# A change to a kernel

A Trainium2 kernel in raw Bass. Each change is traced through the code before it is run; then its result is given, and at the end why.

## The inputs

From the reference program:

~~~python
kernel_name = 'mk_gnn_resnorm_d4_gnn_r16_b4ee9a'
~~~

The reference program's inputs, by name, type and shape:

~~~text
x: float32 [6250, 128]
src: int32 [200000]
dst: int32 [200000]
edge_attr_3: float32 [200000, 3]
edge_weight1: float32 [200000, 1]
L0_gnn_t_emb: float32 [128]
L0_gnn_g1: float32 [128]
L0_gnn_bn1: float32 [128]
L0_gnn_W1: float32 [128, 128]
L0_gnn_b1: float32 [128]
L0_gnn_Wt1: float32 [128, 128]
L0_gnn_bt1: float32 [128]
L0_gnn_g2: float32 [128]
L0_gnn_bn2: float32 [128]
L0_gnn_W2: float32 [128, 128]
L0_gnn_b2: float32 [128]
L0_gnn_Wt2: float32 [128, 128]
L0_gnn_bt2: float32 [128]
L1_gnn_W: float32 [128, 128]
L1_gnn_att_src: float32 [4, 32]
L1_gnn_att_dst: float32 [4, 32]
L1_gnn_bias: float32 [128]
L2_gnn_Wq: float32 [128, 128]
L2_gnn_bq: float32 [128]
L2_gnn_Wk: float32 [128, 128]
L2_gnn_bk: float32 [128]
L2_gnn_Wv: float32 [128, 128]
L2_gnn_bv: float32 [128]
L2_gnn_We1: float32 [128, 1]
L2_gnn_be1: float32 [128]
L2_gnn_We2: float32 [8, 128]
L2_gnn_be2: float32 [8]
L2_gnn_Wo: float32 [128, 128]
L2_gnn_bo: float32 [128]
L2_gnn_ln_g: float32 [128]
L2_gnn_ln_b: float32 [128]
L3_gnn_W_msg: float32 [256, 128]
L3_gnn_b_msg: float32 [128]
L3_gnn_W_upd: float32 [256, 128]
L3_gnn_b_upd: float32 [128]
~~~

## The kernel

This version passes the check below. Parts that the changes do not touch are left out, as marked.

~~~python
import itertools
import math
from contextlib import ExitStack
import concourse.bass as bass
from concourse import mybir
F32 = mybir.dt.float32
BF16 = mybir.dt.bfloat16
I32 = mybir.dt.int32
ALU = mybir.AluOpType
ACT = mybir.ActivationFunctionType
AX = mybir.AxisListType
P = 128
N = 6250
C = 128
# ... lines 15 to 19 left out
BC = 7
NCH = NB // BC
# ... lines 22 to 27 left out
H1, D1 = 4, 32
H2, D2 = 8, 16
A1 = C + H1
# ... lines 31 to 47 left out
SIDE = 8
# ... lines 49 to 60 left out
assert NB % BC == 0 and 0 < LAST <= EC and EC % (2 * BODY) == 0 and T % P == 0
# ... lines 62 to 73 left out
class Link:
    def __init__(self, sem):
        self.sem, self.base, self.n, self.turn, self.per = sem, 0, 0, 0, 0
    def loop(self, turn, per):
        self.base += self.n
        self.turn, self.per, self.n = turn, per, 0
    def end(self, turns):
        assert self.n == self.per, (self.n, self.per)
        self.base += turns * self.per
        self.turn, self.per, self.n = 0, 0, 0
# ... lines 84 to 89 left out
def allocate(nc, ctx, a, out):
# ... lines 91 to 101 left out
    k.sem = phase_sem
# ... lines 103 to 109 left out
    k.tab_a_dram = dram("tab_a", (NP, H1))
# ... lines 111 to 118 left out
    k.ident = sb("ident", [P, P])
# ... lines 120 to 137 left out
    k.nodev = sb("nodev", [P, NB, 2 * H1])
    k.asrc = sb("asrc", [P, NB, H1])
    k.wide = k.acc[:, 0:BODY * 2 * C].rearrange("p (m c) -> p m c", c=2 * C)
    k.maxa = sb("maxa", [P, NB * H1])
# ... lines 142 to 147 left out
    room = sb("room", [P, sum(sizes)])
    ends = [sum(sizes[:m + 1]) for m in range(4)]
    k.gat = room[:, 0:ends[0]].rearrange("p (m c) -> p m c", c=A2)
    k.oneh = room[:, ends[0]:ends[1]].rearrange("p (m c) -> p m c", c=P)
    k.hot_t = room[:, ends[1]:ends[2]].rearrange("p (m c) -> p m c", c=G * P)
    k.wk = room[:, ends[2]:ends[3]]
    k.chunk_room = room
    k.tmp = sb("tmp", [P, 256])
    k.offs = sb("offs", [P, NB1])
    k.st = sb("st", [P, BC, 16])
    k.psum_pair = [ctx.enter_context(nc.psum_tensor(f"banks{i}", [P, 1024], F32))[:, :] for i in range(4)]
    k.psum = [k.psum_pair[i // 2][:, i % 2 * 512:(i % 2 + 1) * 512] for i in range(8)]
# ... lines 160 to 184 left out
    k.cell_src = room[:, 0:Q // 2].bitcast(BF16)
    spots = [room[:, Q // 2 + m * HOT:Q // 2 + (m + 1) * HOT] for m in range(3)]
# ... lines 187 to 196 left out
    k.message_strips = k.strips[2:4] + [room[:, 0:HALF_NP]]
# ... lines 198 to 208 left out
def load_phase(nc, k):
# ... lines 210 to 212 left out
    link = Link(k.sem("const_step"))
    pattern = k.h[:, :, :].rearrange("p b c -> p (b c)")
    with nc.Block() as block:
        @block.sync
        def _(sp):
# ... lines 218 to 223 left out
            def load_rows(dst, src, lo, up):
                load(dst[lo:up, :], src[lo * EC:up * EC].rearrange("(p c) -> p c", c=EC))
# ... lines 226 to 247 left out
        def _(act):
            act.wait_ge(filled, 2)
            half = TD // 2
            rows = k.by_src_dram.rearrange("(p s r) f -> p s (r f)", p=P, s=2)
            for s in range(2):
                act.dma_start(rows[:, s, :], pattern[:, 0:half * 4]).then_inc(zero_done, 16)
            rows = k.by_dst_dram.rearrange("(p s r) f -> p s (r f)", p=P, s=2)
            for s in range(2):
                act.dma_start(rows[:, s, :], pattern[:, half * 4:half * 6]).then_inc(zero_done, 16)
            act.wait_ge(zero_done, 64)
        @block.gpsimd
        def _(pool):
            pool.iota(k.ramp_i[:, :], pattern=[[1, P]], base=0, channel_multiplier=0).then_inc(iotas, 1)
            pool.iota(k.idx[:, 0:NG], pattern=[[1, NG]], base=0, channel_multiplier=0).then_inc(iotas, 1)
            pool.iota(k.row_i[:, :], pattern=[[1, 1]], base=0, channel_multiplier=1).then_inc(iotas, 1)
        @block.vector
        def _(dve):
            half = TD // 2
            dve.memset(k.raw_s[96:EP, :], NP).then_inc(padded, 1)
            dve.memset(k.raw_d[96:EP, :], NP).then_inc(padded, 1)
            dve.memset(k.w_f[96:EP, :], 0.0).then_inc(padded, 1)
            link(dve, dve.memset(pattern[:, 0:half * 6], 0.0))
            p4 = pattern[:, 0:half * 4].rearrange("p (r f) -> p r f", f=4)
            p2 = pattern[:, half * 4:half * 6].rearrange("p (r f) -> p r f", f=2)
            dve.memset(p4[:, :, 1:2], PAD).then_inc(filled, 1)
            dve.memset(p2[:, :, 1:2], PAD).then_inc(filled, 1)
            dve.memset(k.ones[:, :], 1.0)
            dve.wait_ge(iotas, 3)
            dve.tensor_copy(k.loc[:, 0:NG], k.idx[:, 0:NG])
            link(dve, dve.tensor_copy(k.ramp[:, :], k.ramp_i[:, :]))
            link(dve, dve.tensor_copy(k.row[:, :], k.row_i[:, :]))
            dve.tensor_scalar(k.ident[:, :], k.ramp[:, :], k.row[:, 0:1], None, ALU.is_equal)
            dve.tensor_scalar(k.ident_bf[:, :], k.ramp[:, :], k.row[:, 0:1], None, ALU.is_equal)
            dve.tensor_scalar(k.lower[:, :], k.ramp[:, :], k.row[:, 0:1], None, ALU.is_lt)
            dve.tensor_copy(k.ramp_pair[:, :, 0], k.ramp[:, :])
            dve.tensor_copy(k.ramp_pair[:, :, 1], k.ramp[:, :])
            dve.tensor_scalar(k.below[:, :], k.ramp[:, :], k.row[:, 0:1], None, ALU.is_gt)
            dve.tensor_scalar(k.upto[:, :], k.ramp[:, :], k.row[:, 0:1], None, ALU.is_ge).then_inc(k.const, 1)
def fields_phase(nc, k):
    link = Link(k.sem("field_step"))
    with nc.Block() as block:
        @block.vector
        def _(dve):
            dve.tensor_copy(k.src_rec[:, :, 2], k.w_f)
            dve.memset(k.src_rec[:, :, 3], 0.0)
            link(dve, dve.tensor_scalar(k.shifted, k.raw_d, 7, None, ALU.arith_shift_right))
            dve.tensor_copy(k.dhi_bf, k.shifted)
            link(dve, dve.tensor_copy(k.dhi, k.shifted))
            link(dve, dve.tensor_scalar(k.shifted, k.raw_d, P - 1, None, ALU.bitwise_and))
            dve.tensor_copy(k.dlo_bf, k.shifted)
            link(dve, dve.tensor_scalar(k.mask, k.dhi, float(NB), PAD, ALU.is_ge, ALU.mult))
            link(dve, dve.tensor_tensor(k.dst_rec[:, :, 1], k.shifted, k.mask, ALU.add))
            dve.tensor_scalar(k.src_rec[:, :, 0], k.raw_d, float(NP - 1), None, ALU.min)
            dve.tensor_scalar(k.dst_rec[:, :, 0], k.raw_s, float(NP - 1), None, ALU.min)
            link(dve, dve.tensor_scalar(k.shifted, k.raw_s, 7, None, ALU.arith_shift_right))
            link(dve, dve.tensor_copy(k.shi_bf, k.shifted))
            link(dve, dve.tensor_scalar(k.shifted, k.raw_s, P - 1, None, ALU.bitwise_and))
            link(dve, dve.tensor_scalar(k.mask, k.shi_bf, float(NB), PAD, ALU.is_ge, ALU.mult))
            dve.tensor_tensor(k.src_rec[:, :, 1], k.shifted, k.mask, ALU.add)
            dve.tensor_scalar(k.shi64_bf, k.shi_bf, 64.0, None, ALU.mult)
            dve.scalar_tensor_tensor(k.cell_key, k.shi_bf, 64.0, k.dhi, ALU.mult, ALU.add)
# ... lines 309 to 317 left out
def count_phase(nc, k):
    made, taken, zeroed, summed, drained, turned, rounded, ended, compared, tabled = (k.sem("count_" + n) for n in (
        "made", "taken", "zeroed", "summed", "drained", "turned", "rounded", "ended", "compared", "tabled"))
    tallied, dst_summed, dst_rounded, dst_compared, dst_tabled = (k.sem("count_" + n) for n in (
        "tallied", "dst_summed", "dst_rounded", "dst_compared", "dst_tabled"))
    link = Link(k.sem("count_step"))
# ... lines 324 to 335 left out
    end, total = k.st[0:NB, 0, 3:4], k.st[0:NB1, 0, 4:5]
# ... lines 337 to 340 left out
    groups_i, groups = k.tmp[0:NB1, 64:64 + NB1].bitcast(I32), k.tmp[0:NB1, 128:128 + NB1]
    before, shift = k.tmp[0:NB1, 192:192 + NB1], k.cell_shift[0:NB1, :]
    count, base = k.cell_count[0:NB1, :], k.cell_base[0:NB1, :]
    with nc.Block() as block:
        @block.vector
        def _(dve):
# ... lines 347 to 357 left out
            with dve.Fori(1, TURNS // 2) as i:
# ... lines 359 to 361 left out
            dve.wait_ge(turned, 1)
            dve.tensor_copy(k.deg[:, :], degrees[:, 0:NB])
            link(dve, dve.tensor_copy(count, cells))
            dve.sem_inc(tallied, 1)
# ... lines 366 to 378 left out
            link(dve, dve.tensor_tensor_scan(before, groups, k.zeros[0:NB1, 0:NB1], 0.0, ALU.add, ALU.add))
            link(dve, dve.tensor_tensor(before, before, groups, ALU.subtract))
            link(dve, dve.scalar_tensor_tensor(shift, before, float(GE), sums[0:NB1, 64:64 + NB1], ALU.mult, ALU.add))
            dve.wait_ge(ended, 1)
            link(dve, dve.tensor_scalar(first, prefix[0:NB1, 0:1], float(GE), None, ALU.mult))
            link(dve, dve.tensor_copy(end, prefix[0:NB, 1:2]))
            link(dve, dve.tensor_scalar(base, base, first, None, ALU.add))
            dve.tensor_tensor(shift, shift, base, ALU.subtract)
            dve.tensor_scalar(past, k.loc[0:NB, 0:NG], end, None, ALU.is_ge).then_inc(compared, 1)
            link(dve, dve.tensor_copy(dst_end, prefix[0:NB, 2:3]))
            dve.tensor_scalar(dst_past, k.loc[0:NB, 0:NG], dst_end, None, ALU.is_ge).then_inc(dst_compared, 1)
            for which, done, bank in (("src", tabled, 4), ("dst", dst_tabled, 6)):
# ... lines 391 to 393 left out
                dve.tensor_scalar(table[0:1, 0:512], k.psum[bank][0:1, 0:512], float(NB - 1), None, ALU.min)
                dve.tensor_scalar(table[0:1, 512:NG], k.psum[bank + 1][0:1, 0:NG - 512], float(NB - 1), None, ALU.min)
        @block.tensor
        def _(pe):
            pe.wait_ge(zeroed, 1)
            pe.matmul(counts, none[:, 0:NB1], none[:, 0:BOTH], start=True, stop=False, skip_group_check=True)
            with pe.Fori(0, TURNS // 2) as i:
# ... lines 401 to 409 left out
            pe.transpose(cells, by_to[:, 0:NB1], k.ident[0:NB1, 0:NB1])
            pe.transpose(degrees, by_to[:, NB1:BOTH], k.ident[0:NB1, 0:NB1]).then_inc(turned, 1)
# ... lines 412 to 430 left out
class Stream:
    def __init__(self, k):
        self.k = k
        self.made, self.turned, self.turn_copied, self.spread, self.ranked, self.added, self.table_copied, \
            self.looked, self.picked, self.slotted = (k.sem("stream_" + n) for n in (
                "made", "turned", "turn_copied", "spread", "ranked", "added", "table_copied", "looked", "picked",
                "slotted"))
        self.link = Link(k.sem("stream_step"))
        self.shifted = k.sem("stream_shifted")
        size = NB1 * 8
        room = k.chunk_room
        hots = [room[:, m * size:(m + 1) * size].bitcast(BF16).rearrange("p (o c i) -> p o c i", o=8, i=2)
                for m in range(4)]
        self.hot_s, self.hot_d = hots[0:2], hots[2:4]
        room = room[:, 4 * size:]
        self.turn_sb = [room[0:NB1, m * 512:(m + 1) * 512] for m in range(2)]
        room = room[:, 1024:]
        self.tables = [room[0:NB1, m * P:m * P + 2 * NB1] for m in range(4)]
        room = room[:, 4 * P:]
        self.matches = [room[:, m * P:(m + 1) * P] for m in range(4)]
        room = room[:, 4 * P:]
        self.chosen = [room[:, m * 64:m * 64 + NB1] for m in range(8)]
        room = room[:, 8 * 64:]
        take = lambda m: room[:, m * 32:(m + 1) * 32].rearrange("p (s t) -> p s t", s=2)
# ... lines 455 to 462 left out
    def vector(self, dve):
        k, link = self.k, self.link
# ... lines 465 to 468 left out
        def body(i, r, first, last, count=None):
# ... lines 470 to 506 left out
        with dve.Fori(1, TURNS // 2 - 1) as i:
            link.loop(i - 1, 10)
            body(i * 2, 0, False, False)
            body(i * 2 + 1, 1, False, False)
        link.end(TURNS // 2 - 2)
        body(TURNS - 2, 0, False, False)
        body(TURNS - 1, 1, False, True)
    def tensor(self, pe):
        k = self.k
        pe.matmul(self.table, k.ident[0:NB1, 0:NB1], k.cell_base[0:NB1, :], start=True, stop=False,
                  skip_group_check=True).then_inc(self.added, 1)
        def turn(i, r, g, first):
# ... lines 519 to 523 left out
            last.then_inc(self.turned, 1)
# ... lines 525 to 559 left out
        with pe.Fori(1, TURNS // 2 - 1) as i:
# ... lines 561 to 564 left out
    def scalar(self, act):
        k = self.k
        def copy_turn(i, g, first):
            act.wait_ge(self.turned, i * 4 + g + 1)
# ... lines 569 to 583 left out
        with act.Fori(1, TURNS - 1) as i:
            body(i, False, False)
        body(TURNS - 1, False, True)
class Incidence:
    def __init__(self, nc, k):
        self.nc, self.k = nc, k
        self.spanned, self.placed, self.split, self.chosen, self.used, self.addressed, self.numbered = (
            k.sem("incidence_" + n) for n in ("spanned", "placed", "split", "chosen", "used", "addressed", "numbered"))
        self.link = Link(k.sem("incidence_step"))
# ... lines 593 to 609 left out
        self.number, self.valid, self.last, self.value, self.first, self.apart = (
            acc[:, m * 32:m * 32 + QJ] for m in range(6))
        acc = acc[:, 192:]
        self.low, self.up, self.scale, self.spare_i, self.spare, self.spare_1, self.back, self.sign, self.stride, \
            self.start, self.sixteenth, self.place = (acc[:, m:m + 1] for m in range(12))
        self.place_i = acc[:, 12:13].bitcast(I32)
        self.low, self.up, self.scale = self.low[0:NB, :], self.up[0:NB, :], self.scale[0:NB, :]
        self.spare_i = self.spare_i.bitcast(I32)
    def vector(self, dve):
        k, link = self.k, self.link
# ... lines 620 to 641 left out
        link(dve, dve.tensor_copy(self.up, table[:, 0, NB - 1:NB]))
        dve.wait_ge(self.numbered, 2)
        link(dve, dve.tensor_copy(self.of_row, self.of_row.bitcast(I32)))
        for m in range(8):
            numbers = self.of_row[:, m * QC:(m + 1) * QC]
            link(dve, dve.tensor_scalar(self.past, numbers, self.up, None, ALU.is_ge))
# ... lines 648 to 660 left out
        dve.sem_inc(self.split, 1)
        for b, (j, n) in enumerate(self.loads):
# ... lines 663 to 672 left out
            dve.sem_inc(self.used, 1)
# ... lines 674 to 698 left out
    def tensor(self, pe):
# ... lines 700 to 704 left out
        for b, (j, n) in enumerate(self.loads):
            if b >= 8:
                pe.wait_ge(self.used, b - 7)
# ... lines 708 to 724 left out
class Scatter:
# ... lines 726 to 732 left out
    def gpsimd(self, pool, lo, up, slotted=None, extra=None):
        for t in range(lo, up):
            if slotted and t % ROUND_COLUMNS == 0:
                pool.wait_ge(slotted, t // ROUND_COLUMNS + 1)
            if extra and t == lo + 4 * ROUND_COLUMNS:
                extra(pool)
            turn, r = divmod((t - lo) // HALF, self.SETS)
            if (t - lo) % HALF == 0 and turn:
# ... lines 741 to 744 left out
        for r in range(self.SETS):
            pool.wait_ge(self.scattered[r], ((up - lo) // HALF - r + self.SETS - 1) // self.SETS * HALF * 16)
def rank_phase(nc, k):
    turned = k.sem("we2_turned")
    scatter, head, stream, incidence = Scatter(k, "src"), Scatter(k, "dst"), Stream(k), Incidence(nc, k)
    with nc.Block() as block:
        @block.gpsimd
        def _(pool):
            incidence.gpsimd(pool)
            scatter.gpsimd(pool, 0, EC, slotted=stream.slotted)
            head.gpsimd(pool, 0, HEAD)
        @block.sync
        def _(sp):
            incidence.sync(sp)
        @block.scalar
        def _(act):
            stream.scalar(act)
        @block.tensor
        def _(pe):
            pe.transpose(k.psum[7][:, 0:H2], k.we2[:, :], k.ident[0:H2, 0:H2]).then_inc(turned, 1)
            stream.tensor(pe)
            pe.wait_ge(stream.slotted, TURNS)
            incidence.tensor(pe)
        @block.vector
        def _(dve):
            dve.wait_ge(turned, 1)
            dve.tensor_copy(k.we2t[:, :], k.psum[7][:, 0:H2])
            stream.vector(dve)
            incidence.vector(dve)
def second_scatter_phase(nc, k):
    scatter = Scatter(k, "dst")
    loaded, turned, copied, rowed, halved, sined, taken = (k.sem("cut_" + s) for s in (
        "loaded", "turned", "copied", "rowed", "halved", "sined", "taken"))
# ... lines 778 to 784 left out
    link = Link(k.sem("cut_step"))
# ... lines 786 to 795 left out
    both = T // (2 * SIDE)
    def store(eng, c, j, s):
        _, places = nc.values_load_multi_w_load_instructions(
            k.addr_row[c][:, bass.ds(j * SUB + s * SIDE, SIDE)],
            engines=[(mybir.EngineType.SP, mybir.EngineType.Activation)[c]], min_val=0, max_val=NB * NP + 31,
            skip_runtime_bounds_check_because="cell addresses are made from block numbers below NB")
        for m, place in enumerate(places):
# ... lines 803 to 805 left out
    with nc.Block() as block:
        @block.gpsimd
        def _(pool):
            def cell_rows(pool):
                pool.wait_ge(rowed, 32 * (T // P))
                for j in range(QJ):
                    pool.indirect_dma_start(
                        k.cell_rows[:, j, :], None, k.inc_rows_dram,
                        bass.IndirectOffsetOnAxis(k.inc_col[:, j:j + 1], axis=0)).then_inc(gathered, 16)
            scatter.gpsimd(pool, HEAD, EC, extra=cell_rows)
        @block.sync
        def _(sp):
            sp.dma_start(rec, k.by_src_dram.rearrange("(p t) f -> p t f", p=P)[:, 0:T, :]).then_inc(loaded, 16)
            for m in range(T // P):
                sp.wait_ge(copied, m + 1)
# ... lines 821 to 838 left out
            with sp.Fori(0, both - 1) as j:
# ... lines 840 to 843 left out
            with sp.Fori(both - 1, CELL_TURNS) as j:
# ... lines 845 to 856 left out
        def _(pe):
            pe.wait_ge(loaded, 16)
            for m in range(T // P):
                if m >= 2:
                    pe.wait_ge(copied, m - 1)
                for u, f in enumerate((0, 1, 2)):
                    last = pe.transpose(k.psum[m % 2][:, u * P:(u + 1) * P], rec[:, m * P:(m + 1) * P, f], k.ident[:, :])
                last.then_inc(turned, 1)
            pe.wait_ge(copied, T // P)
            for b, (j, n) in enumerate(rounds):
# ... lines 867 to 869 left out
                for u in range(n):
                    last = pe.matmul(flag[:, u * P:(u + 1) * P],
                                     k.inc_flag[:, j + u:j + u + 1].to_broadcast([P, P]), k.ident[:, :],
                                     start=True, stop=True)
                if j + n == QJ:
                    last = pe.matmul(flag[:, n * P:(n + 1) * P],
                                     k.inc_flag[:, QJ:QJ + 1].to_broadcast([P, P]), k.ident[:, :],
# ... lines 877 to 880 left out
                for u in range(n):
                    pe.matmul(to[:, u * P:(u + 1) * P], k.cell_rows[:, j + u, 0:P], k.ident[:, :], start=True, stop=False)
                    last = pe.matmul(to[:, u * P:(u + 1) * P], k.inc_neg[:, j + u:j + u + 1].to_broadcast([P, P]),
                                     k.ident[:, :], start=False, stop=True)
                last.then_inc(mapped, 1)
                for u in range(n):
                    last = pe.matmul(frm[:, u * P:(u + 1) * P], k.cell_rows[:, j + u, P:2 * P], k.ident[:, :],
# ... lines 888 to 916 left out
            with pe.Fori(1, both) as j:
                body(j, False, True)
            with pe.Fori(both, CELL_TURNS) as j:
                body(j, False, False)
        @block.scalar
        def _(act):
# ... lines 923 to 925 left out
            for b, (j, n) in enumerate(rounds):
                for m, out in enumerate((k.cell_flag, k.cell_dst, k.cell_src)):
# ... lines 928 to 942 left out
            def body(j, first, units, kept_units):
                for s in range(2):
# ... lines 945 to 947 left out
                    before = (j, 0) if s else (j - 1, 1)
                    if first and not s:
                        continue
                    if kept_units[s]:
                        for b in range(U):
                            keep_bias(before[0], before[1] * U + b)
                    store(act, 1, *before)
            act.wait_ge(addressed, 48)
            body(0, True, True, (False, True))
            with act.Fori(1, both) as j:
                body(j, False, True, (True, True))
            body(both, False, False, (True, False))
            with act.Fori(both + 1, CELL_TURNS) as j:
# ... lines 961 to 963 left out
        def _(dve):
            dve.wait_ge(loaded, 16)
            for m in range(T // P):
                dve.wait_ge(turned, m + 1)
                if m >= 4:
                    dve.wait_ge(rowed, 32 * (m - 3))
                dve.tensor_copy(rows[m % 4], k.psum[m % 2][:, 0:3 * P]).then_inc(copied, 1)
# ... lines 971 to 982 left out
            dve.wait_ge(copied, T // P)
            dve.sem_inc(taken, 1)
# ... lines 985 to 990 left out
            def collect(j, s, first):
                for m in range(SIDE):
                    if m % 4 == 0:
                        dve.wait_ge(grown, j * 4 + s * 2 + m // 4 + 1)
                    for c in range(2):
# ... lines 996 to 999 left out
                        before = k.ones[:, :] if first and m == 0 else k.cells[:, c * SIDE + (m - 1) % SIDE, :]
                        dve.scalar_tensor_tensor(
                            k.cells[:, c * SIDE + m, :], before,
# ... lines 1003 to 1009 left out
            with dve.Fori(1, CELL_TURNS) as j:
# ... lines 1011 to 1023 left out
def prepare_phase(nc, k):
    turned, copied, summed, spread, plus_one, rooted = (k.sem("prep_" + n) for n in (
        "turned", "copied", "summed", "spread", "plus_one", "rooted"))
    link = Link(k.sem("prep_step"))
# ... lines 1028 to 1030 left out
    with nc.Block() as block:
        @block.sync
        def _(sp):
            sp.dma_start(k.x[:, 0:NB - 1, :], k.a["x"][0:(NB - 1) * P, :].rearrange("(b p) c -> p b c", p=P))\
                .then_inc(x_loaded, 16)
            sp.dma_start(k.bias_dram, k.big[:, :]).then_inc(spilled, 16)
            sp.wait_ge(x_clear, 1)
            sp.dma_start(k.x[0:REM, NB - 1, :], k.a["x"][(NB - 1) * P:N, :]).then_inc(x_loaded, 16)
            sp.wait_ge(x_loaded, 32)
            sp.wait_ge(spilled, 16)
        @block.tensor
        def _(pe):
            for m, n in enumerate(turn):
                last = pe.transpose(k.psum[0][:, m * C:(m + 1) * C], k.w[n][:, :], k.ident[:, :])
            last.then_inc(turned, 1)
            pe.wait_ge(spread, 1)
            pe.matmul(k.psum[2][:, 0:C], temb_rep, k.w["L0_gnn_Wt1"][:, :], start=True, stop=True)
            pe.matmul(k.psum[2][:, C:2 * C], temb_rep, k.w["L0_gnn_Wt2"][:, :], start=True, stop=True)\
                .then_inc(summed, 1)
        @block.scalar
        def _(act):
            act.wait_ge(plus_one, 1)
            act.activation(k.dinv[:, :], k.dinv[:, :], ACT.Sqrt).then_inc(rooted, 1)
        @block.vector
        def _(dve):
            dve.memset(k.x[:, NB - 1, :], 0.0).then_inc(x_clear, 1)
            dve.tensor_scalar(k.dinv[:, :], k.deg[:, :], 1.0, None, ALU.add).then_inc(plus_one, 1)
            dve.tensor_scalar(temb_rep, k.ones[:, :], k.temb[:, 0:1], None, ALU.mult).then_inc(spread, 1)
            dve.wait_ge(turned, 1)
            for m, n in enumerate(turn):
                dve.tensor_copy(k.w[n][:, :], k.psum[0][:, m * C:(m + 1) * C])
            dve.wait_ge(rooted, 1)
            link(dve, dve.reciprocal(k.dinv[:, :], k.dinv[:, :]))
            dve.wait_ge(summed, 1)
            for m, (b, bt) in enumerate((("L0_gnn_b1", "L0_gnn_bt1"), ("L0_gnn_b2", "L0_gnn_bt2"))):
                link(dve, dve.tensor_tensor(k.v[b][:, :], k.v[b][:, :], k.v[bt][:, :], ALU.add))
                link(dve, dve.tensor_tensor(k.v[b][:, :], k.v[b][:, :], k.psum[2][:, m * C:(m + 1) * C],
                                            ALU.add))
# ... lines 1069 to 1075 left out
        def _(sp):
            sp.dma_start(rec, source.rearrange("(p t) f -> p t f", p=P)[:, 0:T, :]).then_inc(loaded, 16)
            if which == "dst":
                sp.dma_start(k.big[:, :], k.bias_dram).then_inc(k.restored, 16)
            else:
                sp.wait_ge(k.restored, 16)
        @block.vector
        def _(dve):
            dve.wait_ge(loaded, 16)
            dve.tensor_copy(k.idx[:, 0:T], rec[:, :, 0])
            dve.tensor_copy(k.loc[:, 0:T], rec[:, :, 1])
            dve.memset(k.loc[:, T:T + G], PAD)
def pass_phase(nc, k, name, which, table, row, kind):
    n = name + "_"
    hot, turned, copied, looked, scored, weighed, ready, ready_too, matched, reduced, added = (
        k.sem(n + s) for s in ("hot", "turned", "copied", "looked", "scored", "weighed", "ready",
# ... lines 1092 to 1094 left out
    link = Link(k.sem(n + "step"))
# ... lines 1096 to 1105 left out
    looks = {"gat": 2 * H1, "logit": C}.get(kind, 0)
# ... lines 1107 to 1112 left out
    diag = k.acc[:, 0:MAX_RING * G * H1 * P].rearrange("p (s t h c) -> p s t h c", s=MAX_RING, t=G, h=H1)
    peaks = k.wk[:, 0:2 * H1].rearrange("p (s h) -> p s h", s=2)
    sums = k.wk[:, 0:G * H1].rearrange("p (t h) -> p t h", h=H1)
    z = k.wk[:, G * H1:3 * G * H1].rearrange("p (s t h) -> p s t h", s=2, h=H1)
# ... lines 1117 to 1120 left out
        _, values = nc.values_load_multi_w_load_instructions(
            blocks[0:1, bass.ds(at, count)], engines=[eng.engine], min_val=0, max_val=NB - 1,
            skip_runtime_bounds_check_because="the table holds block numbers clamped to the last block")
# ... lines 1124 to 1127 left out
    def turns(eng, stages, reads=None):
# ... lines 1129 to 1133 left out
        with eng.Fori(1, IT) as i:
# ... lines 1135 to 1155 left out
    used = {"logit": scored}.get(kind, matched)
    with nc.Block() as block:
# ... lines 1158 to 1162 left out
        if from_lists:
            @block.sync
            def _(sp):
                for q in range(QUARTERS):
                    load_quarter(sp, 0, q)
                with sp.Fori(1, IT) as i:
                    for q in range(QUARTERS):
                        sp.wait_ge(matched, i * GB + (q + 1) * (QUARTER // G) - GB)
                        load_quarter(sp, i, q)
        if keeps:
            rows, lo, up = keeps
            @block.sync
            def _(sp):
                with sp.Fori(0, IT) as i:
                    for q in range(QUARTERS):
                        for m in range(q * QUARTER, (q + 1) * QUARTER):
                            sp.wait_ge(k.gathered[m], i * 16 + base + 16)
                        columns = bass.ds((i * BODY + q * QUARTER) * (up - lo), QUARTER * (up - lo))
                        sp.dma_start(rows[:, columns].rearrange("p (m c) -> p m c", c=up - lo),
                                     far[:, q * QUARTER:(q + 1) * QUARTER, lo:up]).then_inc(kept[q], 16)
                for q in range(QUARTERS):
                    sp.wait_ge(kept[q], IT * 16)
        @block.gpsimd
        def _(pool):
# ... lines 1187 to 1197 left out
            for first in range(0, T, QUARTER):
                if first >= BODY:
                    pool.wait_ge(used, (first - BODY + QUARTER) // G)
                    if keeps:
                        pool.wait_ge(kept[first % BODY // QUARTER], first // BODY * 16)
                    pool.sem_inc(k.passed, 1)
# ... lines 1204 to 1208 left out
        def _(act):
            def turn_hot(g, i, j):
                act.wait_ge(turned, g + 1)
                act.activation(k.hot_t[:, j % 2, :], tb[j % 2][:, 0:G * P], ACT.Copy).then_inc(copied, 1)
# ... lines 1213 to 1220 left out
            def diagonals(g, i, j):
                arrived(act, i, j)
                wait(act, matched, g + 1 - MAX_RING)
                for t in range(G):
                    for hd in range(H1):
                        if (t, hd) != (G - 1, H1 - 1):
                            last = act.activation(diag[:, j % MAX_RING, t, hd, :], k.ident[:, :], ACT.Copy,
# ... lines 1228 to 1236 left out
        def _(pe):
            def turn(g, i, j):
                pe.wait_ge(hot, g + 1)
                wait(pe, copied, g - 1)
                for t in range(G):
                    last = pe.transpose(tb[j % 2][:, t * P:(t + 1) * P], k.oneh[:, ring(j) + t, :],
                                        k.ident[:, :])
                last.then_inc(turned, 1)
            def look(g, i, j):
                b = block_number(pe, g, j)
                pe.wait_ge(copied, g + 1)
# ... lines 1248 to 1282 left out
        def _(dve):
# ... lines 1284 to 1294 left out
            def diagonal(g, i, j):
                arrived(dve, i, j)
                wait(dve, matched, g + 1 - MAX_RING)
                dve.tensor_scalar(diag[:, j % MAX_RING, G - 1, H1 - 1, :], k.ident[:, :],
                                  k.gat[:, ring(j) + G - 1, A1 - 1:A1], None, ALU.mult).then_inc(ready_too, 1)
            def reduce_peaks(g, i, j):
                dve.wait_ge(matched, g + 1)
                wait(dve, added, g - 1)
                view = k.psum_pair[j % MAX_RING].rearrange("p (t h c) -> p h t c", t=G, h=H1)
                dve.tensor_reduce(peaks[:, j % 2, :], view, AX.XY, ALU.max).then_inc(reduced, 1)
            def take_peaks(g, i, j):
# ... lines 1306 to 1308 left out
                mine = k.maxa[:, bass.ds(b * H1, H1)]
# ... lines 1310 to 1312 left out
            def sum_scores(g, i, j):
# ... lines 1314 to 1316 left out
                dve.tensor_tensor(sums, k.gat[:, ring(j):ring(j) + G, C:A1], endpoint_values(j)[:, :, 0:H1],
# ... lines 1318 to 1321 left out
            def lower_scores(g, i, j):
                dve.wait_ge(leaned, g + 1)
                dve.tensor_tensor(sums, sums, endpoint_values(j)[:, :, H1:2 * H1], ALU.subtract)\
# ... lines 1325 to 1329 left out
            def message(g, i, j):
                dve.wait_ge(weighed, g + 1)
                rows = k.gat[:, ring(j):ring(j) + G, 0:C].rearrange("p t (h c) -> p t h c", h=H1)
                wts = k.gat[:, ring(j):ring(j) + G, C:C + H1].unsqueeze(3).to_broadcast([P, G, H1, D1])
# ... lines 1334 to 1371 left out
def gather_phase(nc, k, name, rows, strips, total):
# ... lines 1373 to 1375 left out
    summed, drained_a, drained_v, turned, out_a, out_v = (k.sem(n + s) for s in (
        "summed", "drained_a", "drained_v", "turned", "out_a", "out_v"))
# ... lines 1378 to 1383 left out
    with nc.Block() as block:
        @block.sync
        def _(sp):
            for m, (half, src) in enumerate(steps):
                if m >= ring:
                    sp.wait_ge(summed, (m - ring + 1) * BANKS)
                sp.dma_start(strips[m % ring], cells[src, :, half * HALF_NP:(half + 1) * HALF_NP])\
                    .then_inc(loaded[m % ring], 16)
        @block.tensor
        def _(pe):
            for m, (half, src) in enumerate(steps):
                pe.wait_ge(loaded[m % ring], 16 * (m // ring + 1))
                for b in range(BANKS):
                    if half and src == 0:
                        if b in mine_a:
                            pe.wait_ge(drained_a, b + 1)
                        else:
                            pe.wait_ge(drained_v, b - 3)
                    pe.matmul(k.psum[b][:, 0:WID], rows[:, src, :], strips[m % ring][:, b * WID:(b + 1) * WID],
                              start=(src == 0), stop=(src == NB - 1)).then_inc(summed, 1)
            pe.wait_ge(drained_a, 2 * len(mine_a))
            pe.wait_ge(drained_v, 2 * len(mine_v))
            for g, (b, width) in enumerate(quads):
                if g >= 8:
                    pe.wait_ge((out_a, out_v)[g % 2], (g - 8) // 2 + 1)
                for u in range(width):
                    last = pe.transpose(k.psum[g % 8][:, u * P:(u + 1) * P], k.acc[:, (b + u) * P:(b + u + 1) * P],
                                        k.ident[:, :])
                last.then_inc(turned, 1)
        @block.scalar
        def _(act):
            for half in range(2):
                for b in mine_a:
                    act.wait_ge(summed, (half * NB + NB - 1) * BANKS + b + 1)
                    to, frm = drain(half, b)
                    act.activation(to, frm, ACT.Copy).then_inc(drained_a, 1)
            for g, (b, width) in enumerate(quads):
                if g % 2 == 0:
                    act.wait_ge(turned, g + 1)
                    act.activation(total[:, b * P:(b + width) * P], k.psum[g % 8][:, 0:width * P], ACT.Copy)\
                        .then_inc(out_a, 1)
        @block.vector
        def _(dve):
            for half in range(2):
                for b in mine_v:
                    dve.wait_ge(summed, (half * NB + NB - 1) * BANKS + b + 1)
                    to, frm = drain(half, b)
                    dve.tensor_copy(to, frm).then_inc(drained_v, 1)
            for g, (b, width) in enumerate(quads):
                if g % 2:
                    dve.wait_ge(turned, g + 1)
                    dve.tensor_copy(total[:, b * P:(b + width) * P], k.psum[g % 8][:, 0:width * P]).then_inc(out_v, 1)
class Chunk:
    def __init__(self, nc, k, name):
        self.nc, self.k, self.name = nc, k, name
        self.link = Link(k.sem(name + "_step"))
        self.rows_ready, self.turned, self.copied, self.product, self.asked, self.given, self.to_store, \
            self.stored = (k.sem(f"{name}_{s}") for s in (
                "rows_ready", "turned", "copied", "product", "asked", "given", "to_store", "stored"))
# ... lines 1443 to 1450 stand in the diff
        k, link, st = self.k, self.link, self.k.st
        for b in range(BC):
            last = dve.bn_stats(st[:, b, 0:6], src[:, b, :])
        link(dve, last)
        dve.sem_inc(k.passed, 1)
        for b in range(BC):
            last = dve.bn_aggr(st[:, b, 6:8], st[:, b, 0:6])
        link(dve, last)
        dve.tensor_scalar(st[:, :, 8], st[:, :, 7], EPS, None, ALU.add).then_inc(self.asked, 1)
        self.ask(dve, i, n, per)
        link(dve, dve.reciprocal(st[:, :, 10], st[:, :, 9]))
        for b in range(BC):
            last = dve.tensor_scalar(dst[:, b, :], src[:, b, :], st[:, b, 6:7], st[:, b, 10:11],
                                     ALU.subtract, ALU.mult)
        link(dve, last)
    def bc(self, vector):
        return vector.unsqueeze(1).to_broadcast([P, BC, C])
def by_blocks(tensor, i):
    return tensor[:, bass.ds(i * BC, BC), :]
def by_heads(rows, heads):
    return rows.rearrange("p b (h d) -> p b h d", h=heads)
def halves():
    return ((0, 0, 4), (1, 4, BC))
def dense_phase(nc, k, name, before, after, mats, jobs, stores=()):
    c = Chunk(nc, k, name)
    link = c.link
# ... lines 1477 to 1495 stand in the diff
                        last.then_inc(c.copied, 1)
                    else:
# ... lines 1498 to 1525 stand in the diff
                            .then_inc(c.stored, 16)
                    sp.wait_ge(c.stored, i * (16 * len(stores)) + 16 * len(stores))
                    sp.sem_inc(c.room, 1)
def product(k, m):
    return k.psum_pair[1 + m][:, 0:BC * C].rearrange("p (b c) -> p b c", c=C)
def sqrt_job(c, act):
    return act.activation(c.k.st[:, :, 9], c.k.st[:, :, 8], ACT.Sqrt)
def silu_job(c, act):
    return act.activation(c.s, c.s, ACT.Silu)
def stage_gcn_in(k):
    def before(c, dve, i):
        link = c.link
        c.norm(dve, i, 1, 1, by_blocks(k.x, i), c.y)
        link(dve, dve.tensor_tensor(c.y, c.y, c.bc(k.v["L0_gnn_g1"][:, :]), ALU.mult))
        dve.tensor_tensor(c.y, c.y, c.bc(k.v["L0_gnn_bn1"][:, :]), ALU.add).then_inc(c.rows_ready, 1)
    before.links = 5
    return before, gcn_out(k)
def gcn_out(k):
    def after(c, dve, i):
        link = c.link
        inv = k.dinv[:, bass.ds(i * BC, BC)].unsqueeze(2).to_broadcast([P, BC, C])
        link(dve, dve.tensor_tensor(by_blocks(k.h, i), product(k, 0), inv, ALU.mult))
    after.links = 1
    return after
def gcn_sum(k, c, dve, i, bias):
    link = c.link
    inv = k.dinv[:, bass.ds(i * BC, BC)].unsqueeze(2).to_broadcast([P, BC, C])
    acc = k.total[:, bass.ds(i * (BC * C), BC * C)].rearrange("p (b c) -> p b c", c=C)
# ... lines 1554 to 1557 left out
def stage_gcn_mid(k):
    def before(c, dve, i):
        link = c.link
# ... lines 1561 to 1563 left out
        dve.tensor_tensor(c.y, c.y, c.bc(k.v["L0_gnn_bn2"][:, :]), ALU.add).then_inc(c.rows_ready, 1)
    before.links = 7
    return before, gcn_out(k)
def stage_gcn_out(k):
    def before(c, dve, i):
        link = c.link
# ... lines 1570 to 1574 left out
        copy(dve, c.y, x).then_inc(c.rows_ready, 1)
    before.links = 8
    def after(c, dve, i):
        link = c.link
        h = by_blocks(k.h, i)
        link(dve, copy(dve, h, product(k, 0)))
        link(dve, dve.tensor_tensor(c.s, h, c.bc(k.v["L1_gnn_att_src"][:, :]), ALU.mult))
        link(dve, dve.tensor_reduce(by_blocks(k.asrc, i), by_heads(c.s, H1), AX.X, ALU.add))
        link(dve, dve.tensor_tensor(c.s, h, c.bc(k.v["L1_gnn_att_dst"][:, :]), ALU.mult))
        link(dve, dve.tensor_reduce(by_blocks(k.nodev, i)[:, :, 0:H1], by_heads(c.s, H1), AX.X, ALU.add))
    after.links = 5
    return before, after
def extreme_phase(nc, k, name, src, width, use):
    turned, diagonal, spread, ready = (k.sem(f"{name}_{s}") for s in ("turned", "diagonal", "spread", "ready"))
    link = Link(k.sem(name + "_step"))
    part = k.tmp[:, 32:32 + width]
    top = k.tmp[0:width, 64:65]
    diag = k.tmp[0:width, 96:96 + width]
    with nc.Block() as block:
        @block.vector
        def _(dve):
            src(dve, link, part)
            dve.sem_inc(ready, 1)
            dve.wait_ge(turned, 1)
            link(dve, dve.tensor_reduce(top, k.psum[0][0:width, 0:P], AX.X, ALU.max))
            dve.tensor_scalar(diag, k.ident[0:width, 0:width], top, None, ALU.mult).then_inc(diagonal, 1)
            dve.wait_ge(spread, 1)
            link(dve, dve.tensor_copy(k.tmp[:, 0:width], k.psum[1][:, 0:width]))
            use(dve, link)
        @block.tensor
        def _(pe):
            pe.wait_ge(ready, 1)
            pe.transpose(k.psum[0][0:width, 0:P], part, k.ident[:, :]).then_inc(turned, 1)
            pe.wait_ge(diagonal, 1)
            pe.matmul(k.psum[1][:, 0:width], k.ones[0:width, :], diag, start=True, stop=True)\
                .then_inc(spread, 1)
def shift_phase(nc, k):
    stored, to_store, room = k.sem("shift_stored"), k.sem("shift_to_store"), k.sem("shift_room")
# ... lines 1613 to 1615 left out
    def use(dve, link):
        low = k.tmp[:, 0:H1].unsqueeze(1).to_broadcast([P, NB, H1])
        link(dve, dve.tensor_tensor(k.asrc[:, :, :], k.asrc[:, :, :], low, ALU.add))
        link(dve, dve.tensor_tensor(k.nodev[:, :, 0:H1], k.nodev[:, :, 0:H1], low, ALU.subtract))
        link(dve, dve.tensor_scalar(k.asrc[:, :, :], k.asrc[:, :, :], 0.0, None, ALU.max))
    extreme_phase(nc, k, "low", src, H1, use)
    with nc.Block() as block:
        @block.sync
        def _(sp):
            rows = k.tab_h_dram.rearrange("(b p) c -> p b c", p=P)
            with nc.allow_non_contiguous_dma(reason="four floats beside each row"):
                sp.dma_start(k.tab_a_dram.rearrange("(b p) c -> p b c", p=P), k.asrc[:, :, :])\
                    .then_inc(stored, 16)
                sp.dma_start(rows[:, :, 0:C], k.h[:, :, :]).then_inc(stored, 16)
                sp.dma_start(rows[:, :, C:A1], k.asrc[:, :, :]).then_inc(stored, 16)
            sp.wait_ge(stored, 48)
def leaky(dve, link, out, rows, tmp):
    link(dve, dve.tensor_scalar(tmp, rows, 0.2, None, ALU.mult))
    link(dve, dve.tensor_tensor(out, rows, tmp, ALU.max))
def gat_maximum_phase(nc, k):
    asked, given = k.sem("self_asked"), k.sem("self_given")
    link = Link(k.sem("self_step"))
    with nc.Block() as block:
        d = k.nodev[:, :, 0:H1]
        m = k.nodev[:, :, H1:2 * H1]
        maxa = k.maxa[:, :].rearrange("p (b h) -> p b h", h=H1)
        tmp = k.wk[:, 0:NB * H1].rearrange("p (b h) -> p b h", h=H1)
        tmp2 = k.wk[:, NB * H1:2 * NB * H1].rearrange("p (b h) -> p b h", h=H1)
        @block.vector
        def _(dve):
            link(dve, dve.tensor_tensor(maxa, maxa, d, ALU.add))
            leaky(dve, link, m, maxa, tmp)
            link(dve, dve.tensor_tensor(tmp2, k.asrc[:, :, :], d, ALU.add))
            leaky(dve, link, maxa, tmp2, tmp)
            dve.tensor_tensor(maxa, maxa, m, ALU.subtract).then_inc(asked, 1)
        @block.scalar
        def _(act):
            act.wait_ge(asked, 1)
            act.activation(maxa, maxa, ACT.Exp).then_inc(given, 1)
            act.wait_ge(given, 1)
def stage_gat_out(k):
    def tanh_job(c, act):
        return act.activation(c.s, c.s, ACT.Tanh)
    def before(c, dve, i):
        link = c.link
        acc = k.acc[:, bass.ds(i * (BC * A1), BC * A1)].rearrange("p (b c) -> p b c", c=A1)
        own = k.maxa[:, bass.ds(i * (BC * H1), BC * H1)].rearrange("p (b h) -> p b h", h=H1)
# ... lines 1663 to 1669 stand in the diff
        link(dve, dve.tensor_tensor(by_heads(c.s, H1), by_heads(c.s, H1),
                                    den.unsqueeze(3).to_broadcast([P, BC, H1, D1]), ALU.mult))
        dve.tensor_tensor(c.s, c.s, c.bc(k.v["L1_gnn_bias"][:, :]), ALU.add).then_inc(c.asked, 1)
        c.ask(dve, i, 1, 2)
        x = by_blocks(k.x, i)
        link(dve, dve.tensor_tensor(c.s, c.s, x, ALU.add))
        c.norm(dve, i, 2, 2, c.s, x)
        copy(dve, c.y, x).then_inc(c.rows_ready, 1)
    before.links = 11
    def after(c, dve, i):
        link = c.link
        link(dve, dve.tensor_tensor(by_blocks(k.h, i), product(k, 0), c.bc(k.v["L2_gnn_bq"][:, :]), ALU.add))
# ... lines 1682 to 1688 stand in the diff
    lg = k.big[:, :].rearrange("p (t h) -> p t h", h=H2)
    def src(dve, link, part):
        link(dve, dve.tensor_reduce(part, k.big[:, :].rearrange("p (t h) -> p h t", h=H2), AX.X, ALU.max))
    def use(dve, link):
        top = k.tmp[:, 0:H2].unsqueeze(1).to_broadcast([P, T, H2])
        link(dve, dve.tensor_tensor(lg, lg, top, ALU.subtract))
    extreme_phase(nc, k, "top", src, H2, use)
    done = k.sem("exp_done")
    with nc.Block() as block:
        @block.scalar
        def _(act):
            act.activation(k.big[:, :], k.big[:, :], ACT.Exp).then_inc(done, 1)
            act.wait_ge(done, 1)
def stage_attention_out(k):
    def before(c, dve, i):
        link = c.link
        acc = k.acc[:, bass.ds(i * (BC * A2), BC * A2)].rearrange("p (b c) -> p b c", c=A2)
        den = c.s[:, 0, 0:BC * H2].rearrange("p (b h) -> p b h", h=H2)
        link(dve, dve.tensor_scalar(den, acc[:, :, C:A2], 1e-8, None, ALU.add))
        link(dve, dve.reciprocal(den, den))
        dve.tensor_tensor(by_heads(c.y, H2), by_heads(acc[:, :, 0:C], H2),
                          den.unsqueeze(3).to_broadcast([P, BC, H2, D2]), ALU.mult).then_inc(c.rows_ready, 1)
    before.links = 2
    def after(c, dve, i):
        link = c.link
        x = by_blocks(k.x, i)
        link(dve, dve.tensor_tensor(c.s, product(k, 0), c.bc(k.v["L2_gnn_bo"][:, :]), ALU.add))
# ... lines 1716 to 1721 left out
    after.links = 13
    return before, after
def stage_message_mid(k):
    def before(c, dve, i):
        copy(dve, c.y, by_blocks(k.x, i)).then_inc(c.rows_ready, 1)
    before.links = 0
    def after(c, dve, i):
        link = c.link
        link(dve, dve.tensor_tensor(c.s, product(k, 0), c.bc(k.v["L3_gnn_b_msg"][:, :]), ALU.add))
        times = k.deg[:, bass.ds(i * BC, BC)].unsqueeze(2).to_broadcast([P, BC, C])
        link(dve, dve.tensor_tensor(by_blocks(k.h, i), c.s, times, ALU.mult))
        part = k.big[:, bass.ds(i * (BC * C), BC * C)].rearrange("p (b c) -> p b c", c=C)
        link(dve, dve.tensor_tensor(part, product(k, 1), c.bc(k.v["L3_gnn_b_upd"][:, :]), ALU.add))
        link(dve, dve.tensor_tensor(part, part, by_blocks(k.x, i), ALU.add))
    after.links = 4
    return before, after
def stage_message_sum(k):
    def before(c, dve, i):
        acc = k.message_total[:, bass.ds(i * (BC * C), BC * C)].rearrange("p (b c) -> p b c", c=C)
        copy(dve, c.y, acc).then_inc(c.rows_ready, 1)
    before.links = 0
    def after(c, dve, i):
        c.link(dve, dve.tensor_tensor(by_blocks(k.h, i), by_blocks(k.h, i), product(k, 0), ALU.add))
    after.links = 1
    return before, after
def stage_message_out(k):
    def before(c, dve, i):
        copy(dve, c.y, by_blocks(k.h, i)).then_inc(c.rows_ready, 1)
    before.links = 0
    def after(c, dve, i):
        link = c.link
        part = k.big[:, bass.ds(i * (BC * C), BC * C)].rearrange("p (b c) -> p b c", c=C)
        link(dve, dve.tensor_tensor(c.s, part, product(k, 0), ALU.add))
        c.norm(dve, i, 1, 1, c.s, by_blocks(k.x, i))
    after.links = 5
    return before, after
# ... lines 1758 to 1761 left out
        def _(sp):
            sp.dma_start(k.out[0:(NB - 1) * P, :].rearrange("(b p) c -> p b c", p=P), k.x[:, 0:NB - 1, :])\
                .then_inc(stored, 16)
            sp.dma_start(k.out[(NB - 1) * P:N, :], k.x[0:REM, NB - 1, :]).then_inc(stored, 16)
            sp.wait_ge(stored, 32)
def build(nc, a, out):
    with ExitStack() as ctx:
# ... lines 1769 to 1790 left out
        before, after, tanh_job = stage_gat_out(k)
        run(dense_phase, "gat_out", before, after, [k.w[n] for n in ("L2_gnn_Wq", "L2_gnn_Wk", "L2_gnn_Wv")],
# ... lines 1793 to 1819 left out
~~~

## The check

Each version is built for the chip and then run in the instruction-level simulator with its race detector on. The run must end, and the outputs must be finite and agree with the reference within bounds. A version can fail by a data race, a semaphore race, a deadlock, NaN or inf, wrong values, a read of memory that it has not written, or a refusal by the build. The simulator fills memory that was never written with NaN and refuses most reads of bytes that still belong to an earlier tile.

## Change 1, to the kernel above

~~~diff
--- before.py
+++ after.py
@@ -1443,8 +1443,11 @@
         self.room = k.sem(name + "_room")
         f = k.chunk_room
         w = BC * C
-        self.y, self.yt, self.s, self.o = (f[:, m * w:(m + 1) * w].rearrange("p (b c) -> p b c", c=C)
-                                           for m in range(4))
+        parts = [f[:, m * w:(m + 1) * w].rearrange("p (b c) -> p b c", c=C) for m in range(6)]
+        self.ys, self.ss, self.yt, self.o = parts[0:2], parts[2:4], parts[4], parts[5]
+        self.used = k.sem(name + "_used")
+    def select(self, i):
+        self.y, self.s = self.ys[i % 2], self.ss[i % 2]
     def ask(self, dve, i, n, per):
         dve.wait_ge(self.given, i * per + n)
     def norm(self, dve, i, n, per, src, dst):
@@ -1477,19 +1480,30 @@
     with nc.Block() as block:
         @block.vector
         def _(dve):
-            with dve.Fori(0, NCH) as i:
-                link.loop(i, before.links + after.links)
+            def first_half(i):
+                c.select(i)
+                if stores and i >= 2:
+                    dve.wait_ge(c.room, i)
                 before(c, dve, i)
-                if mats:
-                    dve.wait_ge(c.product, i + 1)
+            first_half(0)
+            for i in range(NCH):
+                if i + 1 < NCH:
+                    first_half(i + 1)
+                c.select(i)
+                dve.wait_ge(c.product, i + 1)
                 after(c, dve, i)
-            link.end(NCH)
+                if stores:
+                    dve.wait_ge(c.to_store, i + 1)
+                dve.sem_inc(c.used, 1)
         @block.scalar
         def _(act):
-            with act.Fori(0, NCH) as i:
+            for i in range(NCH):
+                c.select(i)
                 for n, job in enumerate(jobs):
                     if job == "turn":
                         act.wait_ge(c.turned, i + 1)
+                        if i:
+                            act.wait_ge(c.product, i)
                         for bank, lo, up in halves():
                             last = act.activation(c.yt[:, lo:up, :], k.psum[bank][:, 0:(up - lo) * C]
                                                   .rearrange("p (b c) -> p b c", c=C), ACT.Copy)
@@ -1498,28 +1512,31 @@
                         m = len([q for q in jobs[:n + 1] if q != "turn"])
                         act.wait_ge(c.asked, i * len([q for q in jobs if q != "turn"]) + m)
                         job(c, act).then_inc(c.given, 1)
-        if mats:
-            @block.tensor
-            def _(pe):
-                with pe.Fori(0, NCH) as i:
-                    pe.wait_ge(c.rows_ready, i + 1)
+        @block.tensor
+        def _(pe):
+            for i in range(NCH):
+                c.select(i)
+                pe.wait_ge(c.rows_ready, i + 1)
+                for bank, lo, up in halves():
+                    for b in range(lo, up):
+                        last = pe.transpose(k.psum[bank][:, (b - lo) * C:(b - lo + 1) * C], c.y[:, b, :],
+                                            k.ident[:, :])
+                last.then_inc(c.turned, 1)
+                pe.wait_ge(c.copied, i + 1)
+                if i:
+                    pe.wait_ge(c.used, i)
+                for m, mat in enumerate(mats):
                     for bank, lo, up in halves():
                         for b in range(lo, up):
-                            last = pe.transpose(k.psum[bank][:, (b - lo) * C:(b - lo + 1) * C], c.y[:, b, :],
-                                                k.ident[:, :])
-                    last.then_inc(c.turned, 1)
-                    pe.wait_ge(c.copied, i + 1)
-                    for m, mat in enumerate(mats):
-                        for bank, lo, up in halves():
-                            for b in range(lo, up):
-                                last = pe.matmul(k.psum[2 + 2 * m + bank][:, (b - lo) * C:(b - lo + 1) * C],
-                                                 c.yt[:, b, :], mat[:, :], start=True, stop=True)
-                    last.then_inc(c.product, 1)
+                            last = pe.matmul(k.psum[2 + 2 * m + bank][:, (b - lo) * C:(b - lo + 1) * C],
+                                             c.yt[:, b, :], mat[:, :], start=True, stop=True)
+                last.then_inc(c.product, 1)
         if stores:
             @block.sync
             def _(sp):
                 sp.sem_inc(c.room, 1)
-                with sp.Fori(0, NCH) as i:
+                for i in range(NCH):
+                    c.select(i)
                     sp.wait_ge(c.to_store, i + 1)
                     for table, rows in stores:
                         sp.dma_start(table.rearrange("(b p) c -> p b c", p=P)[:, bass.ds(i * BC, BC), :], rows(c))\
@@ -1663,7 +1680,7 @@
         rep = own.unsqueeze(3).to_broadcast([P, BC, H1, D1])
         link(dve, dve.tensor_tensor(by_heads(c.s, H1), by_heads(by_blocks(k.h, i), H1), rep, ALU.mult))
         link(dve, dve.tensor_tensor(c.s, c.s, acc[:, :, 0:C], ALU.add))
-        den = c.o[:, 0, 0:BC * H1].rearrange("p (b h) -> p b h", h=H1)
+        den = k.tmp[:, 0:BC * H1].rearrange("p (b h) -> p b h", h=H1)
         link(dve, dve.tensor_tensor(den, own, acc[:, :, C:A1], ALU.add))
         link(dve, dve.tensor_scalar(den, den, 1e-16, None, ALU.add))
         link(dve, dve.reciprocal(den, den))
@@ -1682,7 +1699,6 @@
         dve.wait_ge(c.room, i + 1)
         link(dve, dve.tensor_tensor(c.o, product(k, 1), c.bc(k.v["L2_gnn_bk"][:, :]), ALU.add))
         dve.tensor_tensor(c.s, product(k, 2), c.bc(k.v["L2_gnn_bv"][:, :]), ALU.add).then_inc(c.to_store, 1)
-        dve.wait_ge(c.room, i + 2)
     after.links = 2
     return before, after, tanh_job
 def softmax_phase(nc, k):
~~~

### Trace

**1. Hunks in order.**
- `Chunk`: six parts of w = BC*C = 7*128 = 896 floats each in `k.chunk_room`. `ys` and `ss` are pairs, `yt` and `o` single, with a new semaphore `used`. `select(i)` rebinds `y` and `s` by parity.
- DVE: `Fori` and `link.loop/end` give way to an unrolled Python loop, and `before(i+1)` is issued ahead of `after(i)`. There are new waits on `room` and `to_store`, and an increment of `used`.
- ACT: unrolled, with `product >= i` ahead of writing `yt`.
- PE: unrolled, with `used >= i` ahead of the matmuls into banks 2 to 7. The `if mats` guard is removed.
- SP: unrolled with `select`.
- `stage_gat_out`: `den` moves from `c.o` to `k.tmp[:, 0:28]`, and the trailing `room >= i+2` wait goes.

**2. Trip counts and names.** N = 6250 on 128 partitions gives 49 blocks, so NCH = 7 and i runs 0..6. Does each engine see the right `c.s` and `c.y`? `select` acts while instructions are being emitted. DVE calls it in `first_half` and again before `after(i)`, since `first_half(i+1)` has rebound it; ACT, PE and SP call it at each turn. `silu_job` and `tanh_job` read `c.s` at emission, after ACT's `c.select(i)`; `rows(c)` is called after SP's. Parities agree.

**3. Link.** With `loop` gone, `turn` and `per` stay 0 and `n` grows. `fields_phase` calls a Link in just that way. The body of the call is left out; nothing printed requires `end`. An integer i goes into `bass.ds(i * BC, BC)` and into `i * per + n`, both plain arithmetic.

**4. DVE order and deadlock, norm in `before` (gcn_in).** DVE issues before(0), before(1), after(0), before(2), after(1), ..., before(6), after(5), after(6). before(1) needs `given >= 2`. If sqrt precedes turn in the job list, which is left out, ACT reaches sqrt 1 only after turn 0. Turn 0 needs `turned >= 1`; PE gives it once `rows_ready >= 1`, which before(0) raised. So sqrt 1 is reached. after(0) needs `product >= 1`: PE transposed chunk 0, `copied >= 1` came from ACT, and i = 0 has no `used` wait. Middle trip, i = 3: the matmuls wait `used >= 3`, raised after after(2), which needs only `product >= 3` from chunk 2. ACT turn 3 waits `product >= 3`, likewise chunk 2. Last, i = 6: `used >= 6` follows after(5), and no first_half(7) is issued. Every wait points to an earlier chunk or stage.

**5. Deadlock when asks stand in `after` (message_out).** before(i+1) is one copy and asks nothing of ACT. With turn first and sqrt second, ACT does turn 0, sqrt 0, turn 1. sqrt 0 waits on after(0), and after(0) on `product >= 1`, which turn 0 unlocked. PE may already have transposed chunk 1 while ACT waits at sqrt 0; then its `copied >= 2` wait holds only chunk 1's products. Asks come once per chunk in one place, so `i * per + n` stays monotone. gat_out has both its asks in `before`: given 1, 2 for chunk 0 and 3, 4 for chunk 1.

**6. `ys` reuse.** before(2) overwrites `ys[0]`, which transposes 0 read. DVE has passed `dve.wait_ge(c.product, 1)` in iteration 0 before first_half(2), and product 1 is attached to a matmul later than those transposes. The Trainium skill's TensorE page has matmuls complete in program order, so the transposes are done. before(6) follows product 5 for chunk 4 the same way.

**7. `yt` and PSUM.** Could ACT overwrite `yt` while matmuls read it? Turn i waits `product >= i`, so chunk i-1 has finished. Could PE write banks 0 and 1 under ACT's copy? Transposes i+1 are issued after PE passed `copied >= i+1`, which is attached to ACT's last copy of chunk i. Banks 2 to 7: matmul i waits `used >= i`, but `dve.sem_inc(c.used, 1)` is a sequencer increment, and the skill's PSUM page warns that such an increment does not mean completion. So is the last PSUM read complete? gcn_out, gcn_out's attention variant in stage_gcn_out, message_mid, message_sum and message_out end in a linked operation or link each read of the product. gat_out's last read carries `then_inc(c.to_store, 1)`, and the added `dve.wait_ge(c.to_store, i + 1)` precedes the increment. The unlinked write is thus covered by that line. For attention_out the product read `link(dve, dve.tensor_tensor(c.s, product(k, 0), ...` is linked; the tail is left out, but it comes after that read.

**8. Stores in gat_out.** `room` starts at 1, and after store i it is i+2. after(i) waits `room >= i+1`, meaning store i-1 has landed, before writing the single `c.o`: i = 0 passes at 1, i = 1 needs store 0. first_half(i) for i >= 2 waits `room >= i`, meaning store i-2 has been read out of `ss[i%2]`. For first_half(2) that is 2, store 0, whose `to_store` was raised in iteration 0. For first_half(6) it is store 4. This takes over from the removed `room >= i+2`. SP waits the full `stored` count each turn, so no partial DMA count is mistaken for another, and its final wait covers store 6.

**9. Shared `st` and `k.tmp`.** `st` is single. norm ends each stage with a link or an ACT answer, and its last reads are linked, so the next chunk's `bn_stats` cannot overtake them. `den` in `k.tmp` is written by a linked add, and its final read in the multiply by heads is linked too; before(i+1) follows. 28 of 256 columns are used. The extreme phases use `k.tmp` in other Blocks, with scratch rewritten before reading. Moving it is needed, since store i-1 may still read `c.o` during before(i+1), and it no longer touches that.

**10. Unlinked tails of `before`.** attention_out's last op reads `den` in `ss[i%2]` and raises `rows_ready` unlinked. The following after(i-1) writes the other `ss`; after(i) writes this one only after `product >= i+1`, which follows `rows_ready`. Copies into `c.y` read `k.x` or `k.h` of another block than after(i-1) writes.

**11. Room and empties.** The parts grow from 3584 to 5376 floats. `sum(sizes)` is left out. The printed Stream slices use at least 4*NB1*8 plus 1024 plus three or more pieces of 512, over 4000, so room for 5376 is not shown either way. Data living in columns 3584 to 5375 across a dense phase is not visible. The printed views are scratch of passes or strips loaded within a phase. A dense phase with no mats would be affected by the removed guard, but every printed `after` reads a product.

**12. Weighing.** No printed access is unordered and no wait lacks its increment. The riskiest new access is before(i+2) rewriting `ss[i%2]` while a store may read it, closed by `dve.wait_ge(c.room, i)`. Next is the PSUM refill behind a sequencer increment, closed by the `to_store` wait. What remains is the unseen size of the room. The forecast is a pass.

Verdict before the run: it passes the check (chance of passing: 83 in 100).

### Result

The version passed the check. It also gave the right result on a Trainium2 chip.

## Why change 1 passed

A near version failed with a data race:

~~~text
PsumBankConflict: PSUM bank conflict (core 0): PE WRITE(banks3) and the earlier DVE READ(banks3) both use PSUM bank 6, partitions 0-31, and nothing orders them: the earlier instruction is DVE instruction #22253 and engine PE is only synchronized with DVE instructions through #22252.
Prior Instruction I-27647 : DVE TensorTensor wait:S[gat_out_step_209]>=24 out=[dt.float32@room_set+1792:[[5760, 128], [1, 896]]] in=[dt.float32@banks3_set:[[1024, 128], [1, 896]], dt.float32@v_L2_gnn_bv_set:[[128, 128], [0, 7], [1, 128]]] op=AluOpType.add  update:S[gat_out_to_store_216]++1
[cut]
~~~

From that version to this one:

~~~diff
--- before.py
+++ after.py
@@ -1493,4 +1493,6 @@
                 dve.wait_ge(c.product, i + 1)
                 after(c, dve, i)
+                if stores:
+                    dve.wait_ge(c.to_store, i + 1)
                 dve.sem_inc(c.used, 1)
         @block.scalar
~~~

The tightest place is the refill of the product banks. PE waits `pe.wait_ge(c.used, i)` and then writes banks 2 to 7 for chunk i, while DVE's last read of the previous product must be complete.

In `stage_gat_out` that read is `dve.tensor_tensor(c.s, product(k, 2), ...)`, which is not linked. It carries only `.then_inc(c.to_store, 1)`. A bare `dve.sem_inc(c.used, 1)` after it is a sequencer increment. The PSUM page says the sequencer waits for earlier instructions to be dispatched, not completed.

The line that keeps it right is `dve.wait_ge(c.to_store, i + 1)`, placed just before that increment. `to_store` is attached to the add itself, so the count arrives only when the read is done.

The near version lacks exactly this wait. Its message names the pair: a PE write of `banks3` against a DVE TensorTensor that reads `banks3` and `v_L2_gnn_bv`, and updates `gat_out_to_store`. `product(k, 2)` is `psum_pair[3]`, banks 6 and 7, and the conflict is in bank 6. PE is ordered only through #22252, one instruction short of #22253; #22252 is likely the linked add into `c.o`.

The trace in hindsight. The forecast was right. Step 7 decided it: it asked whether `dve.sem_inc(c.used, 1)` proves the last PSUM read complete, and closed that with the `to_store` wait, the line whose absence the near run reports. Step 12 ranked this risk second, behind the store's reuse of `c.s`.

Step 10 is false in "Copies into `c.y` read `k.x` or `k.h`": `stage_message_sum` copies from `k.message_total`. What its `after` writes is `k.h`.

Step 9 is false where it says that store i-1 may still read `c.o` during before(i+1). `first_half(i+1)` first waits `room >= i+1`, which by step 8's own count comes only after store i-1, and before(1) runs ahead of any store. So the move of `den` to `k.tmp` is harmless, but the reason given does not make it needed.

Steps 3, 4, 7 and 11 leaned on left-out lines: the body of `Link`, the job order, the tail of the attention `after`, and `sum(sizes)`. The message settles step 11's doubt about size, since the room's row is 5760 floats against the 5376 needed; it does not show whether other data lives in columns 3584 to 5375. The pass bears out the others for this run.

To carry over. When a software-pipelined loop lets PE refill PSUM on a bare DVE `sem_inc`, check that the last PSUM read before it is linked, or that its own completion count is waited for first.
